# A change to a kernel

A Trainium2 kernel in raw Bass. Each change is traced through the code before it is run; then its result is given, and at the end why.

## The inputs

From the reference program:

~~~python
kernel_name = 'mk_macaron_d1_jaxref_r8_a0e4fb'
~~~

The reference program's inputs, by name, type and shape:

~~~text
L0_attn_x: float32 [8, 512, 128]
L0_attn_wq: float32 [128, 128]
L0_attn_bq: float32 [128]
L0_attn_wk: float32 [128, 128]
L0_attn_bk: float32 [128]
L0_attn_wv: float32 [128, 128]
L0_attn_bv: float32 [128]
L0_attn_wo: float32 [128, 128]
L0_attn_bo: float32 [128]
L0_ffn_W_r: float32 [128, 128]
L0_ffn_W_k: float32 [128, 128]
L0_ffn_W_v: float32 [128, 128]
L0_ffn_mu_r: float32 [128]
L0_ffn_mu_k: float32 [128]
~~~

## The kernel

This version passes the check below. Lines that stand in the diff are not repeated here, as marked.

~~~python
import numpy as np
import concourse.bass as bass
# ... lines 3 to 10 stand in the diff
def macaron_block(nc: bass.Bass, x: bass.AP, weights: bass.AP, columns: bass.AP, rows: bass.AP, out: bass.AP):
    fp32 = mybir.dt.float32
    bf16 = mybir.dt.bfloat16
    ALU = mybir.AluOpType
    ACT = mybir.ActivationFunctionType
    B, S, D = x.shape
    P = 128
    T = S // P
    DH = D // HEADS
    assert D == P and S == 512
    UNITS = 3 * B
    MV = nc.vector.BN_AGGR_DIM
    def ffn(u):
        return 0 <= u < B or 2 * B <= u < UNITS
    def att(u):
        return B <= u < 2 * B
    def layers(u):
# ... lines 28 to 33 stand in the diff
            return ctx.enter_context(nc.sbuf_tensor(name, shape, dt))
        def sem(name):
            return ctx.enter_context(nc.semaphore(name))
# ... lines 37 to 44 stand in the diff
        ones = sb("ones", [P, 1])
# ... lines 46 to 62 stand in the diff
        kact = ring("kact", 2, [P, S])
        gate = ring("gate", 2, [P, T, D])
        gated = ring("gated", 2, [P, T, D])
        ek = ring("ek", 2, [P, T, D])
        rk = ring("rk", 2, [P, T, D])
        kf = ring("kf", 2, [P, T, D])
        eq = ring("eq", 2, [P, S])
# ... lines 70 to 76 stand in the diff
        den = ring("den", 2, [P, T, HEADS])
        z = ring("z", 2, [P, T, HEADS])
        z_wide = ring("z_wide", 2, [P, T, HEADS, DH])
        qzT = ring("qzT", 2, [P, S])
# ... lines 81 to 87 stand in the diff
        masks_made = sem("masks_made")
        pool_step = sem("pool_step")
        bias_ready = sem("bias_ready")
        bias_step = sem("bias_step")
        setup_done = sem("setup_done")
        stats_done = sem("stats_done")
        mean_var_ready = sem("mean_var_ready")
        var_eps_done = sem("var_eps_done")
        rstd_ready = sem("rstd_ready")
# ... lines 97 to 103 stand in the diff
        r_ready = sem("r_ready")
        kpos_done = sem("kpos_done")
        kact_ready = sem("kact_ready")
        gate_ready = sem("gate_ready")
        v_ready = sem("v_ready")
        gated_ready = sem("gated_ready")
        x_gated = sem("x_gated")
        ak_ready = sem("ak_ready")
        aq_ready = sem("aq_ready")
        ek_ready = sem("ek_ready")
        eq_ready = sem("eq_ready")
        kf_ready = sem("kf_ready")
        qf_ready = sem("qf_ready")
        gram_ps_ready = sem("gram_ps_ready")
        ksum_ps_ready = sem("ksum_ps_ready")
        gram_ready = sem("gram_ready")
        ksum_ready = sem("ksum_ready")
        kvT_ps_ready = sem("kvT_ps_ready")
        kvT_ready = sem("kvT_ready")
        den_ps_ready = sem("den_ps_ready")
        den_done = sem("den_done")
        z_ready = sem("z_ready")
        z_wide_ready = sem("z_wide_ready")
        zT_ready = sem("zT_ready")
        kvo_ps_ready = sem("kvo_ps_ready")
        kvo_ready = sem("kvo_ready")
        qz_ready = sem("qz_ready")
        o_ready = sem("o_ready")
        x_attended = sem("x_attended")
        stored = sem("stored")
        N_CONST = 3
        STEPS = range(-4, UNITS + 1)
        block = ctx.enter_context(nc.Block())
        def tiles(ap):
            return ap.rearrange("(t p) d -> p t d", p=P)
        @block.sync
        def _(sp):
            for c in range(B):
                sp.dma_start(X[:, c], tiles(x[c])).then_inc(x_loaded[c], 16)
            for c in range(B):
                sp.wait_ge(x_gated, B + c + 1)
                sp.dma_start(tiles(out[c]), X[:, c]).then_inc(stored, 16)
            sp.wait_ge(stored, 16 * B)
        @block.gpsimd
        def _(pool):
            nc.gpsimd.memset(ident[:], 0.0).then_inc(pool_step, 1)
            nc.gpsimd.memset(minus_half[:], -0.5).then_inc(pool_step, 1)
            pool.wait_ge(pool_step, 2)
            nc.gpsimd.affine_select(out=ident[:], in_=ident[:], compare_op=ALU.not_equal, fill=1.0, base=0,
                                    pattern=[[-1, P]], channel_multiplier=1).then_inc(id_made, 1)
# ... lines 154 to 170 stand in the diff
            def masks():
                nc.gpsimd.memset(head_mask[:], 1.0).then_inc(pool_step, 1)
                nc.gpsimd.memset(head_of[:], 1.0).then_inc(pool_step, 1)
                pool.wait_ge(pool_step, 4)
                for lo in range(2):
                    base, sign = ((0, 1), (DH - 1, -1))[lo]
                    nc.gpsimd.affine_select(out=head_mask[:], in_=head_mask[:], compare_op=ALU.is_ge, fill=0.0,
                                            base=base, pattern=[[-sign * DH, HEADS], [0, DH]],
                                            channel_multiplier=sign).then_inc(masks_made, 1)
                    nc.gpsimd.affine_select(out=head_of[:], in_=head_of[:], compare_op=ALU.is_ge, fill=0.0,
# ... lines 181 to 211 stand in the diff
                if n > 2:
                    act.wait_ge(kact_ready, n - 2)
                nc.scalar.activation(kpos[u % 2][:], bank_K[u % 2][:], ACT.Relu).then_inc(kpos_done, 1)
            def square_k(u):
                n = layers(u)
                act.wait_ge(kpos_done, n)
                if n > 2:
                    act.wait_ge(v_ready, n - 2)
                nc.scalar.activation(kact[u % 2][:], kpos[u % 2][:], ACT.Square).then_inc(kact_ready, 1)
            def gate_of(u):
                n = layers(u)
                act.wait_ge(r_ready, n)
                if n > 2:
                    act.wait_ge(gated_ready, n - 2)
                nc.scalar.activation(gate[u % 2][:].rearrange("p t d -> p (t d)"), bank_R[u % 2][:], ACT.Tanh,
                                     scale=0.5).then_inc(gate_ready, 1)
            def features_k(u):
                n = atts(u)
                act.wait_ge(ak_ready, n)
                if n > 2:
                    act.wait_ge(kf_ready, n - 2)
                flat = [r[u % 2][:].rearrange("p t d -> p (t d)") for r in (ek, rk)]
                nc.scalar.activation(flat[0], bank_k[:], ACT.Exp)
                nc.scalar.activation(flat[1], bank_k[:], ACT.Relu).then_inc(ek_ready, 1)
            def features_q(u):
                n = atts(u)
                act.wait_ge(aq_ready, n)
                if n > 2:
                    act.wait_ge(qf_ready, n - 2)
                nc.scalar.activation(eq[u % 2][:], bank_q[:], ACT.Exp, bias=COL[:, BQ:BQ + 1])
                nc.scalar.activation(rq[u % 2][:], bank_q[:], ACT.Relu, bias=COL[:, BQ:BQ + 1]).then_inc(eq_ready, 1)
            def widen_z(u):
                n = atts(u)
                act.wait_ge(z_ready, n)
                if n > 2:
                    act.wait_ge(zT_ready, n - 2)
                nc.scalar.activation(z_wide[u % 2][:].rearrange("p t h e -> p (t h) e"),
                                     z[u % 2][:].rearrange("p t h -> p (t h)").unsqueeze(2).to_broadcast([P, T * HEADS, DH]),
                                     ACT.Copy).then_inc(z_wide_ready, 1)
            def take_gram(u):
# ... lines 252 to 286 stand in the diff
                r, c = u % 4, u % B
                if u < B:
                    dve.wait_ge(x_loaded[c], 16)
                elif u < 2 * B:
                    dve.wait_ge(x_gated, c + 1)
# ... lines 292 to 298 stand in the diff
                dve.wait_ge(stats_done, u + 1)
                for t in range(T):
                    last = nc.vector.bn_aggr(mean_var[r][:, t, :], stats[r][:, t, :])
                last.then_inc(mean_var_ready, 1)
            def normalize(u):
                r, c = u % 4, u % B
                dve.wait_ge(rstd_ready, u + 1)
                if u >= 4:
                    dve.wait_ge(t_ready, u - 3)
# ... lines 308 to 328 stand in the diff
                dve.wait_ge(gate_ready, n)
                if n > 2:
                    dve.wait_ge(x_gated, n - 2)
                nc.vector.scalar_tensor_tensor(out=gated[u % 2][:].rearrange("p t d -> p (t d)"),
                                               in0=gate[u % 2][:].rearrange("p t d -> p (t d)"), scalar=1.0,
                                               in1=bank_V[u % 2][:], op0=ALU.add, op1=ALU.mult).then_inc(gated_ready, 1)
            def features_k(u):
# ... lines 336 to 342 stand in the diff
                n = atts(u)
                dve.wait_ge(eq_ready, n)
                nc.vector.scalar_tensor_tensor(out=qfT[u % 2][:], in0=eq[u % 2][:], scalar=1.0, in1=rq[u % 2][:],
                                               op0=ALU.min, op1=ALU.add).then_inc(qf_ready, 1)
# ... lines 347 to 357 stand in the diff
                nc.vector.tensor_tensor(kvT[u % 2][:], bank_g[:, 0:D], head_mask[:].rearrange("p h e -> p (h e)"),
                                        ALU.mult).then_inc(kvT_ready, 1)
            def z_of(u):
                n = atts(u)
                dve.wait_ge(den_ps_ready, n)
                nc.vector.tensor_scalar(den[u % 2][:].rearrange("p t h -> p (t h)"), bank_d[:, 64:64 + T * HEADS],
                                        DEN_EPS, None, ALU.add).then_inc(den_done, 1)
                dve.wait_ge(den_done, n)
                nc.vector.reciprocal(z[u % 2][:], den[u % 2][:]).then_inc(z_ready, 1)
            def scale_q(u):
                n = atts(u)
                dve.wait_ge(zT_ready, n)
                nc.vector.tensor_tensor(qzT[u % 2][:], qfT[u % 2][:], bank_z[:], ALU.mult).then_inc(qz_ready, 1)
# ... lines 371 to 428 stand in the diff
            def ffn_k(u):
                n = layers(u)
                pe.wait_ge(xk_ready, n)
                if n > 2:
                    pe.wait_ge(kpos_done, n - 2)
# ... lines 434 to 440 stand in the diff
                pe.wait_ge(xr_ready, n)
# ... lines 442 to 448 stand in the diff
                    last = nc.tensor.matmul(bank_R[u % 2][:, t * P:(t + 1) * P], xrT[u % 2][:, t * P:(t + 1) * P],
                                            W[:, W_R, :], start=True, stop=True)
                last.then_inc(r_ready, 1)
            def ffn_v(u):
                n = layers(u)
                pe.wait_ge(kact_ready, n)
# ... lines 455 to 461 stand in the diff
                    last = nc.tensor.matmul(bank_V[u % 2][:, t * P:(t + 1) * P], kact[u % 2][:, t * P:(t + 1) * P],
                                            Wv4[:], start=True, stop=True)
# ... lines 464 to 512 stand in the diff
                last.then_inc(den_ps_ready, 1)
# ... lines 514 to 519 stand in the diff
                    last = nc.tensor.transpose(bank_z[:, t * P:(t + 1) * P],
                                               z_wide[u % 2][:, t].rearrange("p h e -> p (h e)"), ident[:])
                last.then_inc(zT_ready, 1)
            def att_kvo(u):
                n = atts(u)
                pe.wait_ge(kvT_ready, n)
                nc.tensor.matmul(bank_g[:, 0:D], kvT[u % 2][:], W[:, WO, :], start=True, stop=True).then_inc(kvo_ps_ready, 1)
            def att_out(u):
# ... lines 528 to 556 stand in the diff
                    ffn_v(s)
# ... lines 558 to 563 stand in the diff
    from concourse.bass_utils import run_bass_kernel_spmd as run
    given = {k: np.ascontiguousarray(v) for k, v in inputs.items()}
    arrays = {
# ... lines 567 to 574 stand in the diff
    args = [nc.dram_tensor(k, v.shape, mybir.dt.from_np(v.dtype), kind="ExternalInput").ap() for k, v in arrays.items()]
    out = nc.dram_tensor("out", arrays["x"].shape, mybir.dt.float32, kind="ExternalOutput").ap()
    macaron_block(nc, *args, out)
    r = run(nc, [arrays], core_ids=[0])
    return r.results[0]["out"]
~~~

## The check

Each version is built for the chip and then run in the instruction-level simulator with its race detector on. The run must end, and the outputs must be finite and agree with the reference within bounds. A version can fail by a data race, a semaphore race, a deadlock, NaN or inf, wrong values, a read of memory that it has not written, or a refusal by the build. The simulator fills memory that was never written with NaN and refuses most reads of bytes that still belong to an earlier tile.

## Change 1, to the kernel above

~~~diff
--- before.py
+++ after.py
@@ -3,8 +3,8 @@
 from concourse import mybir
 from contextlib import ExitStack
 W_R, W_K, W_V, WQ, WK, WV, WO = range(7)
-MU_R, MU_K, BQ = range(3)
-BK, BV, BO = range(3)
+MU_R, MU_K, BQ, BV = range(4)
+BK, BO = range(2)
 HEADS = 16
 LN_EPS = 1e-5
 DEN_EPS = 1e-6
@@ -28,6 +28,8 @@
         return u + 1 if u < B else B if u < 2 * B else u + 1 - B
     def atts(u):
         return min(max(u + 1 - B, 0), B)
+    def act_tiles(u):
+        return range(1, T) if att(u) else range(2, T)
     ctx = ExitStack()
     with ctx:
         def sb(name, shape, dt=fp32):
@@ -37,8 +39,11 @@
         X = sb("X", [P, B, T, D])
         W = sb("W", [P, 7, D])
         Wv4 = sb("Wv4", [P, D])
-        COL = sb("COL", [P, 3])
-        ROW = sb("ROW", [P, 3, D])
+        COL = sb("COL", [P, 4])
+        ROW = sb("ROW", [P, 2, D])
+        prev_mu = sb("prev_mu", [P, 2])
+        bv_heads = sb("bv_heads", [P, D])
+        bv_wo = sb("bv_wo", [P, D])
         ident = sb("ident", [P, P])
         head_mask = sb("head_mask", [P, HEADS, DH])
         head_of = sb("head_of", [P, HEADS])
@@ -46,17 +51,17 @@
         minus_half = sb("minus_half", [P, T])
         third = sb("third", [P, P], bf16)
         bias_k = sb("bias_k", [P, T, D], bf16)
-        bias_o = sb("bias_o", [P, T, D], bf16)
-        part = [[sb(f"part{i}{n}", [P, D], bf16 if n < 2 else fp32) for n in range(4)] for i in range(2)]
+        part = [sb(f"part{n}", [P, D], bf16 if n < 2 else fp32) for n in range(4)]
         def ring(name, n, shape):
             return [sb(f"{name}{i}", shape) for i in range(n)]
         stats = ring("stats", 4, [P, T, nc.vector.BN_STATS_DIM])
         mean_var = ring("mean_var", 4, [P, T, MV])
         var_eps = ring("var_eps", 4, [P, T])
         rstd = ring("rstd", 4, [P, T])
+        neg_mean = ring("neg_mean", 4, [P, T])
+        shift = ring("shift", 4, [P, T])
         xn = ring("xn", 4, [P, T, D])
-        xnT = ring("xnT", 3, [P, 1 + S])
-        diff = ring("diff", 2, [P, S])
+        xnT = ring("xnT", 3, [P, S])
         xkT = ring("xkT", 2, [P, S])
         xrT = ring("xrT", 2, [P, S])
         kpos = ring("kpos", 2, [P, S])
@@ -70,7 +75,9 @@
         rq = ring("rq", 2, [P, S])
         qfT = ring("qfT", 2, [P, S])
         gram = ring("gram", 2, [P, D])
-        ksum_diag = ring("ksum_diag", 2, [P, D])
+        kf2 = ring("kf2", 2, [P, T // 2, D])
+        kf1 = ring("kf1", 2, [P, D])
+        ksum = ring("ksum", 2, [P, 1])
         ksum_head = ring("ksum_head", 2, [P, HEADS])
         kvT = ring("kvT", 2, [P, D])
         kvo = ring("kvo", 2, [P, D])
@@ -81,7 +88,8 @@
         bank = [ctx.enter_context(nc.psum_tensor(f"bank{i}", [P, 512], fp32)) for i in range(8)]
         bank_T = bank[0:2]
         bank_K, bank_R, bank_V = bank[2:4], bank[4:6], bank[6:8]
-        bank_k, bank_q, bank_d, bank_z, bank_g, bank_o = bank[2:8]
+        bank_k, bank_q, bank_d = bank[2], bank[4], bank[6]
+        bank_g, bank_z, bank_o = bank[3], bank[5], bank[7]
         x_loaded = [sem(f"x_loaded{c}") for c in range(B)]
         consts_loaded = sem("consts_loaded")
         id_made = sem("id_made")
@@ -97,7 +105,14 @@
         xn_ready = sem("xn_ready")
         t_ready = sem("t_ready")
         xnT_ready = sem("xnT_ready")
-        diff_ready = sem("diff_ready")
+        mu_x_ready = sem("mu_x_ready")
+        shift_ready = sem("shift_ready")
+        xn_act_ready = sem("xn_act_ready")
+        bo_added = sem("bo_added")
+        kf2_done = sem("kf2_done")
+        kf1_ready = sem("kf1_ready")
+        bv_wo_ps_ready = sem("bv_wo_ps_ready")
+        bv_wo_ready = sem("bv_wo_ready")
         xk_ready = sem("xk_ready")
         xr_ready = sem("xr_ready")
         k_ready = sem("k_ready")
@@ -154,17 +169,30 @@
             def rstd_of(u):
                 r = u % 4
                 pool.wait_ge(mean_var_ready, u + 1)
+                if u >= 4:
+                    pool.wait_ge(xn_act_ready, u - 3)
                 nc.gpsimd.tensor_scalar(var_eps[r][:], mean_var[r][:, :, 1], 1.0, LN_EPS, ALU.mult,
                                         ALU.add).then_inc(var_eps_done, 1)
+                nc.gpsimd.tensor_scalar(neg_mean[r][:], mean_var[r][:, :, 0], -1.0, 0.0, ALU.mult, ALU.add)
                 pool.wait_ge(var_eps_done, u + 1)
                 nc.gpsimd.tensor_tensor(rstd[r][:], var_eps[r][:], minus_half[:], ALU.pow).then_inc(rstd_ready, 1)
-            def difference(u):
-                n = layers(u)
-                pool.wait_ge(xnT_ready, u + 1)
-                if n > 2:
-                    pool.wait_ge(xr_ready, n - 2)
-                nc.gpsimd.tensor_tensor(diff[u % 2][:], xnT[u % 3][:, 1:1 + S], xnT[u % 3][:, 0:S],
-                                        ALU.subtract).then_inc(diff_ready, 1)
+                pool.wait_ge(rstd_ready, u + 1)
+                nc.gpsimd.tensor_tensor(shift[r][:], neg_mean[r][:], rstd[r][:], ALU.mult).then_inc(shift_ready, 1)
+            def add_bo(u):
+                pool.wait_ge(xn_ready, u + 1)
+                pool.wait_ge(xn_act_ready, u + 1)
+                bo = ROW[:, BO, :].unsqueeze(1).to_broadcast([P, T, D])
+                nc.gpsimd.tensor_tensor(X[:, u % B], X[:, u % B], bo, ALU.add).then_inc(bo_added, 1)
+            def sum_kf(u):
+                n = atts(u)
+                k = kf[u % 2]
+                pool.wait_ge(kf_ready, n)
+                if n > 2:
+                    pool.wait_ge(ksum_ps_ready, n - 2)
+                nc.gpsimd.tensor_tensor(kf2[u % 2][:], k[:, 0:T // 2, :], k[:, T // 2:T, :], ALU.add).then_inc(kf2_done, 1)
+                pool.wait_ge(kf2_done, n)
+                nc.gpsimd.tensor_tensor(kf1[u % 2][:], kf2[u % 2][:, 0, :], kf2[u % 2][:, 1, :],
+                                        ALU.add).then_inc(kf1_ready, 1)
             def add_gated(u):
                 pool.wait_ge(gated_ready, layers(u))
                 nc.gpsimd.tensor_tensor(X[:, u % B], X[:, u % B], gated[u % 2][:], ALU.add).then_inc(x_gated, 1)
@@ -181,31 +209,47 @@
                                             base=base, pattern=[[-sign * DH, HEADS]],
                                             channel_multiplier=sign).then_inc(masks_made, 1)
                     pool.wait_ge(masks_made, 2 * lo + 2)
+            masks()
             for s in STEPS:
+                if att(s - 1):
+                    sum_kf(s - 1)
+                if ffn(s - 1):
+                    add_gated(s - 1)
                 if 0 <= s + 4 < UNITS:
                     rstd_of(s + 4)
                 if s == 0:
-                    masks()
-                if ffn(s + 2):
-                    difference(s + 2)
-                if ffn(s):
-                    add_gated(s)
+                    pool.wait_ge(consts_loaded, 16 * N_CONST)
+                if att(s + 2):
+                    add_bo(s + 2)
         @block.scalar
         def _(act):
             act.dma_start(COL[:], columns).then_inc(consts_loaded, 16)
             act.dma_start(W[:], weights.rearrange("(i p) d -> p i d", p=P)).then_inc(consts_loaded, 16)
             act.dma_start(ROW[:], rows.partition_broadcast(P)).then_inc(consts_loaded, 16)
+            def normalize(u):
+                r, c = u % 4, u % B
+                act.wait_ge(shift_ready, u + 1)
+                if u >= 4:
+                    act.wait_ge(t_ready, u - 3)
+                    if att(u - 4):
+                        act.wait_ge(gram_ps_ready, atts(u - 4))
+                for t in act_tiles(u):
+                    last = nc.scalar.activation(xn[r][:, t, :], X[:, c, t, :], ACT.Identity,
+                                                bias=shift[r][:, t:t + 1], scale=rstd[r][:, t:t + 1])
+                last.then_inc(xn_act_ready, 1)
             def take_xnT(u):
                 act.wait_ge(t_ready, u + 1)
-                if u == 0:
-                    act.wait_ge(setup_done, 1)
-                if u >= 3:
-                    v = u - 3
-                    if ffn(v):
-                        act.wait_ge(xr_ready, layers(v))
-                    else:
-                        act.wait_ge(aq_ready, atts(v))
-                nc.scalar.activation(xnT[u % 3][:, 1:1 + S], bank_T[u % 2][:], ACT.Copy).then_inc(xnT_ready, 1)
+                if att(u):
+                    if atts(u) > 3:
+                        act.wait_ge(aq_ready, atts(u) - 3)
+                    nc.scalar.activation(xnT[u % 3][:], bank_T[u % 2][:], ACT.Copy).then_inc(xnT_ready, 1)
+                else:
+                    if layers(u) > 2:
+                        act.wait_ge(k_ready, layers(u) - 2)
+                        act.wait_ge(r_ready, layers(u) - 2)
+                    nc.scalar.activation(xkT[u % 2][:], bank_T[u % 2][:], ACT.Copy, scale=COL[:, MU_K:MU_K + 1])
+                    nc.scalar.activation(xrT[u % 2][:], bank_T[u % 2][:], ACT.Copy,
+                                         scale=COL[:, MU_R:MU_R + 1]).then_inc(mu_x_ready, 1)
             def relu_k(u):
                 n = layers(u)
                 act.wait_ge(k_ready, n)
@@ -252,35 +296,26 @@
                 n = atts(u)
                 act.wait_ge(gram_ps_ready, n)
                 nc.scalar.activation(gram[u % 2][:], bank_g[:, 0:D], ACT.Copy).then_inc(gram_ready, 1)
-            def take_kvo(u):
-                n = atts(u)
-                act.wait_ge(kvo_ps_ready, n)
-                if n > 2:
-                    act.wait_ge(o_ready, n - 2)
-                nc.scalar.activation(kvo[u % 2][:], bank_g[:, 0:D], ACT.Copy).then_inc(kvo_ready, 1)
             for s in STEPS:
+                if s == -2:
+                    act.wait_ge(consts_loaded, 16 * N_CONST)
                 if ffn(s):
-                    if s == 0:
-                        act.wait_ge(consts_loaded, 16 * N_CONST)
                     relu_k(s)
                     square_k(s)
                     gate_of(s)
                 if att(s):
                     features_k(s)
-                if att(s - 1):
-                    widen_z(s - 1)
-                if att(s):
                     features_q(s)
-                if att(s - 1):
-                    take_kvo(s - 1)
                 if 0 <= s + 2 < UNITS:
                     take_xnT(s + 2)
                 if att(s):
                     take_gram(s)
+                if att(s - 1):
+                    widen_z(s - 1)
+                if 0 <= s + 3 < UNITS:
+                    normalize(s + 3)
         @block.vector
         def _(dve):
-            for r in range(3):
-                nc.vector.memset(xnT[r][:, 0:1], 0.0)
             nc.vector.memset(ones[:], 1.0)
             nc.vector.memset(third[:], 1.0 / 32).then_inc(setup_done, 1)
             def stats_of(u):
@@ -292,7 +327,7 @@
                 else:
                     dve.wait_ge(x_attended, c + 1)
                 if u >= 4:
-                    dve.wait_ge(rstd_ready, u - 3)
+                    dve.wait_ge(shift_ready, u - 3)
                 for t in range(T):
                     last = nc.vector.bn_stats(stats[r][:, t, :], X[:, c, t, :])
                 last.then_inc(stats_done, 1)
@@ -308,21 +343,19 @@
                     if att(u - 4):
                         dve.wait_ge(gram_ps_ready, atts(u - 4))
                 for t in range(T):
+                    if t in act_tiles(u):
+                        continue
                     last = nc.vector.tensor_scalar(xn[r][:, t, :], X[:, c, t, :], mean_var[r][:, t, 0:1],
                                                    rstd[r][:, t:t + 1], ALU.subtract, ALU.mult)
                 last.then_inc(xn_ready, 1)
             def mix(u):
                 n = layers(u)
-                prev = xnT[u % 3][:, 0:S]
-                dve.wait_ge(diff_ready, n)
-                if n > 2:
-                    dve.wait_ge(k_ready, n - 2)
-                nc.vector.scalar_tensor_tensor(out=xkT[u % 2][:], in0=diff[u % 2][:], scalar=COL[:, MU_K:MU_K + 1],
-                                               in1=prev, op0=ALU.mult, op1=ALU.add).then_inc(xk_ready, 1)
-                if n > 2:
-                    dve.wait_ge(r_ready, n - 2)
-                nc.vector.scalar_tensor_tensor(out=xrT[u % 2][:], in0=diff[u % 2][:], scalar=COL[:, MU_R:MU_R + 1],
-                                               in1=prev, op0=ALU.mult, op1=ALU.add).then_inc(xr_ready, 1)
+                dve.wait_ge(mu_x_ready, n)
+                prev = bank_T[u % 2][:, 0:S - 1]
+                for mixed, m, ready in ((xkT, MU_K, xk_ready), (xrT, MU_R, xr_ready)):
+                    rest = mixed[u % 2][:, 1:S]
+                    nc.vector.scalar_tensor_tensor(out=rest, in0=prev, scalar=prev_mu[:, m:m + 1], in1=rest,
+                                                   op0=ALU.mult, op1=ALU.add).then_inc(ready, 1)
             def gate_values(u):
                 n = layers(u)
                 dve.wait_ge(v_ready, n)
@@ -336,7 +369,8 @@
                 n = atts(u)
                 dve.wait_ge(ek_ready, n)
                 if n > 2:
-                    dve.wait_ge(ksum_ps_ready, n - 2)
+                    dve.wait_ge(gram_ps_ready, n - 2)
+                    dve.wait_ge(kf2_done, n - 2)
                 nc.vector.scalar_tensor_tensor(out=kf[u % 2][:], in0=ek[u % 2][:], scalar=1.0, in1=rk[u % 2][:],
                                                op0=ALU.min, op1=ALU.add).then_inc(kf_ready, 1)
             def features_q(u):
@@ -347,11 +381,15 @@
             def spread_ksum(u):
                 n = atts(u)
                 dve.wait_ge(ksum_ps_ready, n)
-                if n == 1:
-                    dve.wait_ge(masks_made, 4)
-                nc.vector.tensor_scalar(ksum_diag[u % 2][:], ident[:], bank_d[:, 0:1], None, ALU.mult)
+                nc.vector.tensor_copy(ksum[u % 2][:], bank_d[:, 0:1])
                 nc.vector.tensor_scalar(ksum_head[u % 2][:], head_of[:], bank_d[:, 0:1], None,
                                         ALU.mult).then_inc(ksum_ready, 1)
+            def take_kvo(u):
+                n = atts(u)
+                dve.wait_ge(kvo_ps_ready, n)
+                dve.wait_ge(ksum_ready, n)
+                nc.vector.scalar_tensor_tensor(out=kvo[u % 2][:], in0=bv_wo[:], scalar=ksum[u % 2][:], in1=bank_g[:, 0:D],
+                                               op0=ALU.mult, op1=ALU.add).then_inc(kvo_ready, 1)
             def mask_kv(u):
                 n = atts(u)
                 dve.wait_ge(kvT_ps_ready, n)
@@ -371,58 +409,72 @@
             def add_attended(u):
                 n = atts(u)
                 dve.wait_ge(o_ready, n)
+                dve.wait_ge(bo_added, n)
                 xc = X[:, u % B].rearrange("p t d -> p (t d)")
                 nc.vector.tensor_tensor(xc, xc, bank_o[:], ALU.add).then_inc(x_attended, 1)
-            def split_bias(i, row, bias):
-                a, b, rest, rest2 = part[i]
-                k = 3 * i
-                R = ROW[:, row, :]
+            def split_bk():
+                a, b, rest, rest2 = part
+                R = ROW[:, BK, :]
                 nc.vector.tensor_copy(a[:], R).then_inc(bias_step, 1)
-                dve.wait_ge(bias_step, k + 1)
+                dve.wait_ge(bias_step, 1)
                 nc.vector.tensor_tensor(rest[:], R, a[:], ALU.subtract).then_inc(bias_step, 1)
-                dve.wait_ge(bias_step, k + 2)
+                dve.wait_ge(bias_step, 2)
                 nc.vector.tensor_copy(b[:], rest[:]).then_inc(bias_step, 1)
-                dve.wait_ge(bias_step, k + 3)
-                nc.vector.tensor_tensor(rest2[:], rest[:], b[:], ALU.subtract).then_inc(bias_ready, 1)
-                dve.wait_ge(bias_ready, 2 * i + 1)
+                dve.wait_ge(bias_step, 3)
+                nc.vector.tensor_tensor(rest2[:], rest[:], b[:], ALU.subtract).then_inc(bias_step, 1)
+                dve.wait_ge(bias_step, 4)
                 for q, p in enumerate((a, b, rest2)):
                     rows32 = slice(32 * q, 32 * q + 32)
-                    nc.vector.tensor_copy(bias[rows32], p[rows32].unsqueeze(1).to_broadcast([32, T, D]))
-                nc.vector.memset(bias[96:128], 0.0).then_inc(bias_ready, 1)
+                    nc.vector.tensor_copy(bias_k[rows32], p[rows32].unsqueeze(1).to_broadcast([32, T, D]))
+                nc.vector.memset(bias_k[96:128], 0.0).then_inc(bias_ready, 1)
             for s in STEPS:
-                if att(s - 1):
-                    mask_kv(s - 1)
-                    z_of(s - 1)
                 if s == -2:
                     dve.wait_ge(consts_loaded, 16 * N_CONST)
+                    nc.vector.tensor_scalar(prev_mu[:], COL[:, 0:2], -1.0, 1.0, ALU.mult, ALU.add)
                     nc.vector.tensor_scalar(Wv4[:], W[:, W_V, :], 0.25, None, ALU.mult).then_inc(setup_done, 1)
+                    dve.wait_ge(masks_made, 4)
+                    nc.vector.tensor_scalar(bv_heads[:], head_mask[:].rearrange("p h e -> p (h e)"), COL[:, BV:BV + 1],
+                                            None, ALU.mult).then_inc(setup_done, 1)
+                if s == -1:
+                    dve.wait_ge(setup_done, 3)
+                if s == 0:
+                    split_bk()
                 if s == 1:
-                    split_bias(0, BK, bias_k)
-                    split_bias(1, BO, bias_o)
+                    dve.wait_ge(bv_wo_ps_ready, 1)
+                    nc.vector.tensor_copy(bv_wo[:], bank[7][:, 0:D]).then_inc(bv_wo_ready, 1)
+                if att(s - 1):
+                    mask_kv(s - 1)
                 if ffn(s + 1):
                     mix(s + 1)
                 if att(s):
                     features_k(s)
+                if att(s - 1):
+                    spread_ksum(s - 1)
+                    take_kvo(s - 1)
                 if 0 <= s + 4 < UNITS:
                     stats_of(s + 4)
                 if att(s - 1):
-                    scale_q(s - 1)
+                    z_of(s - 1)
                 if att(s):
                     features_q(s)
+                if att(s - 1):
+                    scale_q(s - 1)
                 if 0 <= s + 3 < UNITS:
                     normalize(s + 3)
                 if ffn(s):
                     gate_values(s)
-                if att(s):
-                    spread_ksum(s)
                 if att(s - 1):
                     add_attended(s - 1)
         @block.tensor
         def _(pe):
             def transpose_x(u):
                 pe.wait_ge(xn_ready, u + 1)
+                pe.wait_ge(xn_act_ready, u + 1)
                 if u >= 2:
-                    pe.wait_ge(xnT_ready, u - 1)
+                    if ffn(u - 2):
+                        pe.wait_ge(xr_ready, layers(u - 2))
+                    else:
+                        pe.wait_ge(xnT_ready, atts(u - 2))
                 for t in range(T):
                     last = nc.tensor.transpose(bank_T[u % 2][:, t * P:(t + 1) * P], xn[u % 4][:, t, :], ident[:])
                 last.then_inc(t_ready, 1)
@@ -434,7 +486,7 @@
                 if u == 2 * B:
                     pe.wait_ge(ek_ready, B)
                 if u == 2 * B + 1:
-                    pe.wait_ge(eq_ready, B)
+                    pe.wait_ge(kvo_ready, B)
                 nc.tensor.matmul(bank_K[u % 2][:], W[:, W_K, :], xkT[u % 2][:], start=True, stop=True).then_inc(k_ready, 1)
             def ffn_r(u):
                 n = layers(u)
@@ -442,7 +494,7 @@
                 if n > 2:
                     pe.wait_ge(gate_ready, n - 2)
                 if u == 2 * B:
-                    pe.wait_ge(den_done, B)
+                    pe.wait_ge(eq_ready, B)
                 if u == 2 * B + 1:
                     pe.wait_ge(qz_ready, B)
                 for t in range(T):
@@ -455,7 +507,9 @@
                 if n > 2:
                     pe.wait_ge(gated_ready, n - 2)
                 if u == 2 * B:
-                    pe.wait_ge(kvo_ready, B)
+                    pe.wait_ge(den_done, B)
+                if u == 1:
+                    pe.wait_ge(bv_wo_ready, 1)
                 if u == 2 * B + 1:
                     pe.wait_ge(x_attended, B)
                 for t in range(T):
@@ -464,49 +518,51 @@
                 last.then_inc(v_ready, 1)
             def att_k(u):
                 n = atts(u)
-                pe.wait_ge(xnT_ready, u + 1)
+                pe.wait_ge(xnT_ready, n)
                 if n == 1:
-                    pe.wait_ge(bias_ready, 4)
-                    pe.wait_ge(kpos_done, B)
+                    pe.wait_ge(bias_ready, 1)
+                    pe.wait_ge(kpos_done, B - 1)
                 if n > 1:
                     pe.wait_ge(ek_ready, n - 1)
                 nc.tensor.matmul(bank_k[:], third[:], bias_k[:].rearrange("p t d -> p (t d)"), start=True, stop=False)
                 for t in range(T):
-                    last = nc.tensor.matmul(bank_k[:, t * P:(t + 1) * P], xnT[u % 3][:, 1 + t * P:1 + (t + 1) * P],
+                    last = nc.tensor.matmul(bank_k[:, t * P:(t + 1) * P], xnT[u % 3][:, t * P:(t + 1) * P],
                                             W[:, WK, :], start=False, stop=(t == T - 1))
                 last.then_inc(ak_ready, 1)
             def att_q(u):
                 n = atts(u)
+                if n == 1:
+                    pe.wait_ge(gate_ready, B - 1)
                 if n > 1:
                     pe.wait_ge(eq_ready, n - 1)
-                nc.tensor.matmul(bank_q[:], W[:, WQ, :], xnT[u % 3][:, 1:1 + S], start=True, stop=True).then_inc(aq_ready, 1)
+                nc.tensor.matmul(bank_q[:], W[:, WQ, :], xnT[u % 3][:], start=True, stop=True).then_inc(aq_ready, 1)
             def att_gram(u):
                 n = atts(u)
                 pe.wait_ge(kf_ready, n)
                 if n == 1:
-                    pe.wait_ge(gated_ready, B)
-                    pe.wait_ge(gate_ready, B)
+                    pe.wait_ge(kpos_done, B)
                 if n > 1:
                     pe.wait_ge(kvo_ready, n - 1)
                 for t in range(T):
                     last = nc.tensor.matmul(bank_g[:, 0:D], xn[u % 4][:, t, :], kf[u % 2][:, t, :],
                                             start=(t == 0), stop=(t == T - 1))
                 last.then_inc(gram_ps_ready, 1)
+            def att_ksum(u):
+                n = atts(u)
+                pe.wait_ge(kf1_ready, n)
+                if n == 1:
+                    pe.wait_ge(gated_ready, B - 1)
                 if n > 1:
                     pe.wait_ge(den_done, n - 1)
-                for t in range(T):
-                    last = nc.tensor.matmul(bank_d[:, 0:1], kf[u % 2][:, t, :], ones[:], start=(t == 0), stop=(t == T - 1))
-                last.then_inc(ksum_ps_ready, 1)
+                nc.tensor.matmul(bank_d[:, 0:1], kf1[u % 2][:], ones[:], start=True, stop=True).then_inc(ksum_ps_ready, 1)
             def att_kv(u):
                 n = atts(u)
                 pe.wait_ge(gram_ready, n)
+                nc.tensor.matmul(bank_g[:, 0:D], W[:, WV, :], gram[u % 2][:], start=True, stop=True).then_inc(kvT_ps_ready, 1)
+            def att_den(u):
+                n = atts(u)
+                pe.wait_ge(qf_ready, n)
                 pe.wait_ge(ksum_ready, n)
-                nc.tensor.matmul(bank_g[:, 0:D], W[:, WV, :], gram[u % 2][:], start=True, stop=False)
-                nc.tensor.matmul(bank_g[:, 0:D], ROW[:, BV, :], ksum_diag[u % 2][:], start=False,
-                                 stop=True).then_inc(kvT_ps_ready, 1)
-            def att_den(u):
-                n = atts(u)
-                pe.wait_ge(qf_ready, n)
                 for t in range(T):
                     last = nc.tensor.matmul(bank_d[:, 64 + t * HEADS:64 + (t + 1) * HEADS],
                                             qfT[u % 2][:, t * P:(t + 1) * P], ksum_head[u % 2][:], start=True, stop=True)
@@ -514,6 +570,8 @@
             def att_z(u):
                 n = atts(u)
                 pe.wait_ge(z_wide_ready, n)
+                if n == 1:
+                    pe.wait_ge(gate_ready, B)
                 if n > 1:
                     pe.wait_ge(qz_ready, n - 1)
                 for t in range(T):
@@ -528,29 +586,33 @@
                 n = atts(u)
                 pe.wait_ge(kvo_ready, n)
                 pe.wait_ge(qz_ready, n)
+                if n == 1:
+                    pe.wait_ge(gated_ready, B)
                 if n > 1:
                     pe.wait_ge(x_attended, n - 1)
-                nc.tensor.matmul(bank_o[:], third[:], bias_o[:].rearrange("p t d -> p (t d)"), start=True, stop=False)
                 for t in range(T):
                     last = nc.tensor.matmul(bank_o[:, t * P:(t + 1) * P], qzT[u % 2][:, t * P:(t + 1) * P],
-                                            kvo[u % 2][:], start=False, stop=(t == T - 1))
+                                            kvo[u % 2][:], start=True, stop=True)
                 last.then_inc(o_ready, 1)
             pe.wait_ge(id_made, 1)
             for s in STEPS:
                 if s == 0:
-                    pe.wait_ge(setup_done, 2)
+                    pe.wait_ge(setup_done, 3)
+                    nc.tensor.matmul(bank[7][:, 0:D], bv_heads[:], W[:, WO, :], start=True, stop=True).then_inc(bv_wo_ps_ready, 1)
                 if att(s - 1):
                     att_kv(s - 1)
-                    att_den(s - 1)
                 if ffn(s):
                     ffn_k(s)
                     ffn_r(s)
                 if att(s):
                     att_k(s)
+                if att(s - 1):
+                    att_ksum(s - 1)
+                    att_kvo(s - 1)
+                if att(s):
                     att_q(s)
                 if att(s - 1):
-                    att_z(s - 1)
-                    att_kvo(s - 1)
+                    att_den(s - 1)
                 if 0 <= s + 2 < UNITS:
                     transpose_x(s + 2)
                 if ffn(s):
@@ -558,6 +620,7 @@
                 if att(s):
                     att_gram(s)
                 if att(s - 1):
+                    att_z(s - 1)
                     att_out(s - 1)
 def kernel(**inputs):
     import concourse.bacc as bacc
@@ -567,8 +630,9 @@
         "x": given["L0_attn_x"],
         "weights": np.concatenate([given[f"L0_ffn_{n}"].T for n in ("W_r", "W_k", "W_v")]
                                   + [given[f"L0_attn_{n}"] for n in ("wq", "wk", "wv", "wo")], axis=0),
-        "columns": np.stack([given["L0_ffn_mu_r"], given["L0_ffn_mu_k"], given["L0_attn_bq"]], axis=1),
-        "rows": np.stack([given["L0_attn_bk"], given["L0_attn_bv"], given["L0_attn_bo"]], axis=0),
+        "columns": np.stack([given["L0_ffn_mu_r"], given["L0_ffn_mu_k"], given["L0_attn_bq"], given["L0_attn_bv"]],
+                            axis=1),
+        "rows": np.stack([given["L0_attn_bk"], given["L0_attn_bo"]], axis=0),
     }
     arrays = {k: np.ascontiguousarray(v) for k, v in arrays.items()}
     nc = bacc.Bacc("TRN2", target_bir_lowering=False, num_devices=1)
~~~

### Trace

1. Hunks in order.
- Constants: BV moves to COL (4 columns), and ROW keeps BK and BO.
- `act_tiles` is new.
- Buffers: prev_mu, bv_heads, bv_wo, neg_mean, shift, kf2, kf1 and ksum are added. diff, bias_o, ksum_diag and one set of `part` go. xnT loses its pad column.
- Banks: k=2, q=4, d=6, g=3, z=5, o=7.
- New semaphores: mu_x_ready, shift_ready, xn_act_ready, bo_added, kf2_done, kf1_ready, bv_wo_ps_ready, bv_wo_ready.
- Pool: shift, add_bo and sum_kf are added, masks go first, and add_gated comes one step later.
- ACT: takes part of normalize and writes the scaled xkT/xrT.
- DVE: in-place mix, take_kvo, single split_bk, reordered steps.
- PE: new bank waits, att_ksum apart, bv_wo matmul, bias matmul of bank_o dropped, reordered steps.
- Host: columns and rows match the new indices.

2. Does the mix keep its value? Before, it was mu(x-prev)+prev. Now ACT writes mu·x and DVE adds `prev_mu`·prev, with prev_mu = -mu+1. Column 0 keeps mu·x, as with the former zero pad. bank_T columns run t*128+p, so `[:, 0:S-1]` crosses tile edges correctly. MU_R=0 and MU_K=1 agree with `COL[:, 0:2]`. The DVE op has one PSUM tensor and one SBUF tensor, and out coincides exactly with in1.

3. Ordering of mix. The increment sits on the second ACT copy; ACT is strict FIFO, so mu_x_ready n covers xkT as well. For u=0: normalize at step -3, transpose and take at -2, mix at -1. COL is awaited at ACT s=-2, in full (48). prev_mu is written at DVE s=-2 before Wv4, and `dve.wait_ge(setup_done, 3)` at -1 covers it. ACT overwrites xkT[u%2] after k_ready and r_ready layers-2. At u=2B that is B-1, the unit B-2 in the same slot if B is even, a parity on which the kernel's rings rest throughout. B itself is not printed in the code, but the input list gives `L0_attn_x` as [8, 512, 128], so it is 8.

4. bank_T is now read by ACT and then by DVE. Could PE overwrite it early? transpose_x(u) waits `xr_ready, layers(u - 2)` for FFN units; that increment follows both DVE reads, which follow ACT's. For attention units xnT_ready atts(u-2) suffices, since only ACT reads. ACT and DVE never read one bank together, because mix waits mu_x_ready. xnT has three slots: the fourth attention unit waits aq_ready 1, and aq follows ak on PE.

5. Split normalization. shift = -mean·rstd, and ACT computes rstd·x+shift, equal to DVE's form. FFN: DVE has tiles 0,1 and ACT 2,3. Attention: DVE has 0, ACT 1..3. The owner of a tile changes between uses, but both engines wait t_ready u-3 plus gram_ps_ready where needed, and transpose waits both ready semaphores. neg_mean has no increment. The Trainium skill's page "GPSIMD Engine Reference" says each core starts the next instruction after its own share, and completion needs all eight; so rstd_ready also covers neg_mean in the same partitions. Reuse of rstd/shift at u=4 waits xn_act_ready 1, and DVE's old reads precede mean_var_ready 5. mean_var reuse waits shift_ready u-3, after the neg_mean read.

6. X has a new writer, add_bo. For u=B it runs at step B-2, waits xn_ready B+1 and xn_act_ready B+1, so all normalize reads are over and stats came earlier. add_attended waits bo_added n. ROW is awaited by Pool at s=0. The value is x+bo+attention, seen by the next stats only after x_attended.

7. Value bias algebra. kvT lacks bv[v]·ksum[k]; after masking and WO the missing term is ksum[k]·sum_v mask[v,k]·bv[v]·WO[v,o]. `bv_heads` is mask·bv by partition v, and the bank 7 matmul gives exactly that [k,o]. take_kvo multiplies by ksum per partition k. ksum comes from kf1 transposed times ones: kf2 adds tiles 0+2 and 1+3, and kf1 adds those. The sum is complete.

8. bank 7 at start-up: PE s=0 writes it, DVE s=1 copies it, and ffn_v(1) waits bv_wo_ready 1. ffn_v(0) uses bank 6. DVE's later read of bv_wo at step B+1 follows PE's wait and v_ready. bv_heads needs masks_made 4, which Pool reaches before any step, so that wait cannot lock.

9. Bank handover into attention, B even: bank 2 kpos_done B-1; bank 4 gate_ready B-1; bank 6 gated_ready B-1; bank 3 kpos_done B; bank 5 gate_ready B; bank 7 gated_ready B. Each is the last reader of that parity. Back: bank 2 ek B, bank 4 eq B, bank 6 den_done B, bank 3 kvo_ready B, bank 5 qz B, bank 7 x_attended B. All match the new map.

10. Inside attention, bank_g goes gram, take_gram, kv, mask, kvo, take_kvo; att_gram waits kvo_ready n-1. bank_d goes ksum, then den after ksum_ready, then den_done before the next ksum. Is the removed o_ready n-2 wait for kvo missed? take_kvo(u) is at DVE step u+1; add_attended(u-2), which waited o_ready n-2, is at step u-1. kf reuse waits gram_ps_ready and kf2_done; kf1 reuse waits ksum_ps_ready n-2.

11. Deadlock in a middle step s. PE: kv(s-1), k(s), ksum, kvo, q(s), den, transpose, gram(s), z, out. DVE: mask, features_k, spread, take_kvo, stats, z_of, features_q, scale_q. scale_q waits z, which waits gram(s), needing kf_ready and kvo_ready, both earlier on DVE. ACT widen_z follows take_gram(s), which PE supplies before att_z. Pool sum_kf(s-1) needs kf_ready of step s-1 and, for n > 2, ksum_ps_ready n-2, which PE supplies from step s-2. At step 2B, ffn_v waits den_done B, supplied by z_of before scale_q; take_xnT(2B+2) needs k_ready B+1, issued earlier that step. In the last step Pool runs add_gated(UNITS-1), so the stores end. No cycle appears.

12. bank_o and bias. Four start=True matmuls on disjoint columns: the Trainium skill's page "PSUM — Partial Sum Buffer" says the flag clears bits, not data, and nothing accumulates here. bias_k gets one bias_ready increment after its copies, and att_k waits 1. bias_step runs 1..4 in order.

13. Legality: Pool touches only SBUF. A per-partition scale on ACT.Copy is new; ScalarE takes [128,1] scale operands, whichever function is read. SBUF shrinks: diff alone frees 4096 bytes, against about 4 KiB of small additions and further removals.

14. Nothing found fails. The riskiest access is the in-place mix out of bank_T, closed by `pe.wait_ge(xr_ready, layers(u - 2))`. The forecast is a pass, with leftover risk in the scaled Copy and unseen lines.

Verdict before the run: it passes the check (chance of passing: 87 in 100).

### Result

The version passed the check.

## Why change 1 passed

A near version deadlocked:

~~~text
DeadlockException: Deadlock detected!
simulate(): machine quiescent with 23 timeline(s) still parked — deadlock:
  Core 0: DVE waits for PE, PE waits for DVE.
  Core 0: DVE is stuck at I-1361 (TensorCopy, kernel.py:383): ksum_ps_ready (Sem147) is 7 and must be >= 8. PE I-2049 (Matmult, kernel.py:553) would add 1, but comes 5 instructions after I-2043, where PE is stuck.
  Core 0: PE is stuck at I-2043 (Matmult, kernel.py:500): den_done (Sem153) is 7 and must be >= 8. DVE I-1378 (TensorScalarPtr, kernel.py:400) would add 1, but comes 13 instructions after I-1361, where DVE is stuck.
[cut]
~~~

From that version to this one (the hunks that bear on the fault; 7 others are left out):

~~~diff
--- before.py
+++ after.py
@@ -89,5 +89,6 @@
         bank_T = bank[0:2]
         bank_K, bank_R, bank_V = bank[2:4], bank[4:6], bank[6:8]
-        bank_k, bank_q, bank_d, bank_z, bank_g, bank_o = bank[2:8]
+        bank_k, bank_q, bank_d = bank[2], bank[4], bank[6]
+        bank_g, bank_z, bank_o = bank[3], bank[5], bank[7]
         x_loaded = [sem(f"x_loaded{c}") for c in range(B)]
         consts_loaded = sem("consts_loaded")
@@ -494,5 +495,5 @@
                     pe.wait_ge(gate_ready, n - 2)
                 if u == 2 * B:
-                    pe.wait_ge(den_done, B)
+                    pe.wait_ge(eq_ready, B)
                 if u == 2 * B + 1:
                     pe.wait_ge(qz_ready, B)
@@ -507,5 +508,5 @@
                     pe.wait_ge(gated_ready, n - 2)
                 if u == 2 * B:
-                    pe.wait_ge(kvo_ready, B)
+                    pe.wait_ge(den_done, B)
                 if u == 1:
                     pe.wait_ge(bv_wo_ready, 1)
~~~

The easiest place to break was step 2B, where PE starts the second FFN before it finishes the last attention unit. There PE issues `ffn_k` and `ffn_r`, then `att_ksum(s - 1)`, `att_den(s - 1)` and only later `ffn_v`.

In the near version bank_d was bank 4, which is also `bank_R[0]`, so `ffn_r` waited `den_done, B`. The message gives the cycle: PE is stuck because den_done is 7 and must be 8, so B is 8. DVE is stuck in `spread_ksum` because ksum_ps_ready is 7 and must be 8. The PE matmul that would add it comes 5 instructions after the stuck one. The add to den_done, in `z_of`, comes 13 instructions after the DVE's stuck copy. Each queue is in order, so neither wait can be met.

Here `bank_k, bank_q, bank_d = bank[2], bank[4], bank[6]` puts bank_q under `ffn_r`, which waits `eq_ready, B`. ACT supplies that in step 2B-1, from an `att_q` already issued. The `den_done, B` wait moves to `ffn_v`, on bank 6, after `att_ksum` and `att_den` have been issued. The rule comes from the code's issue order and the message: a wait must not stand ahead, on its own queue, of work its increment depends on.

On a chip. No chip run of this version is shown, and a pass in the simulator leaves that open.

The trace in hindsight. The forecast was right. Steps 9 and 11 decided it: step 9 pairs bank 4 with eq B and bank 6 with den_done B, and step 11 has "ffn_v waits den_done B, supplied by z_of before scale_q". Step 11 did not say why `ffn_r`'s own wait is met; eq_ready B comes from step 2B-1, which closes it.

Steps 3 and 9 rested on B being even, which is not printed in the code; the message's "must be >= 8" on den_done gives B = 8. The pass settles, for the simulator only, the doubts of steps 13 and 14 about the scaled Copy, the in-place mix out of bank_T and the left-out lines.

To carry over. When PSUM banks are shared by two phases of a software pipeline, write out each engine's issue order in the handover step, and check that the wait for a bank's last reader does not stand ahead, on the same queue, of work which that reader depends on.
